# A change to a kernel

A Trainium2 kernel in raw Bass. Each change is traced through the code before it is run; then its result is given, and at the end why.

## The inputs

From the reference program:

~~~python
kernel_name = 'mk_gps_d1_gnn_r8_19b7ab'
~~~

The reference program's inputs, by name, type and shape:

~~~text
x: float32 [2500, 256]
src: int32 [42500]
dst: int32 [42500]
edge_attr_18: float32 [42500, 18]
edge_attr_256: float32 [42500, 256]
edge_attr_54: float32 [42500, 54]
L0_gnn_w_f1a: float32 [54, 64]
L0_gnn_w_f1b: float32 [64, 256]
L0_gnn_w_f2a: float32 [18, 64]
L0_gnn_w_f2b: float32 [64, 256]
L0_gnn_c1_wl: float32 [256, 256]
L0_gnn_c1_bl: float32 [256]
L0_gnn_c1_wr: float32 [256, 256]
L0_gnn_c2_wl: float32 [256, 256]
L0_gnn_c2_bl: float32 [256]
L0_gnn_c2_wr: float32 [256, 256]
L0_gnn_lin1_w: float32 [256, 256]
L0_gnn_lin1_b: float32 [256]
L0_gnn_lin2_w: float32 [256, 256]
L0_gnn_lin2_b: float32 [256]
L0_gnn_cat_w: float32 [512, 256]
L0_gnn_cat_b: float32 [256]
L0_gnn_gn_w: float32 [256]
L0_gnn_gn_b: float32 [256]
L0_gnn_gn_ms: float32 [256]
L0_mix_wq: float32 [256, 256]
L0_mix_bq: float32 [256]
L0_mix_wk: float32 [256, 256]
L0_mix_bk: float32 [256]
L0_mix_wv: float32 [256, 256]
L0_mix_bv: float32 [256]
L0_mix_wo: float32 [256, 256]
L0_mix_bo: float32 [256]
L0_ffn_W_gat: float32 [256, 16]
L0_ffn_att_src: float32 [4, 4]
L0_ffn_att_dst: float32 [4, 4]
L0_ffn_b_gat: float32 [16]
L0_ffn_ln_gamma: float32 [16]
L0_ffn_ln_beta: float32 [16]
L0_ffn_W1: float32 [4, 256, 512]
L0_ffn_b1: float32 [4, 512]
L0_ffn_W2: float32 [4, 512, 256]
L0_ffn_b2: float32 [4, 256]
L0_ffn_edge_index: int32 [2, 131072]
~~~

## The kernel

This version passes the check below. Parts that the changes do not touch are left out, as marked.

~~~python
from contextlib import ExitStack
import numpy as np
import concourse.bass as bass
from concourse import mybir
ALU = mybir.AluOpType
ACT = mybir.ActivationFunctionType
F32 = mybir.dt.float32
BF16 = mybir.dt.bfloat16
I32 = mybir.dt.int32
F22 = mybir.dt.float32r
AX = mybir.AxisListType.X
RMAX = bass.bass_isa.ReduceOp.max
P = 128
N = 2500
C = 256
NB = 125
T = N // NB
NW = 500
NC = N // NW
BW = NW // NB
E1 = 42500
CT = 7
CH = P * CT
NCH = 48
WIN = 64
NWIN = NCH
LAST = -(-(E1 - (NCH - 1) * CH) // CT)
DEPTH = 3
KV = 4
FT = 4
IDX = 6
AHEAD = 2
MIXER = 8 * NC
FOLDS = 5
BY_POOL = (1,)
BY_SCALAR = (0, 2, 3)
BY_VECTOR = (4,)
AFFINE = (3, 4)
KV_LAG = 3
E2 = 131072
EC = E2 // P
HEADS, NEXP = 4, 4
HE = HEADS * NEXP
TS = HE + HEADS
TD = 2 * HEADS
G = 8
ROUNDS = 12
LEAD = 3
STEPS = NC * (NEXP - 1)
DW = 500
DH = N // DW
QUADS = (6, 5, 6, 5)
SAFE = 16.0
SORT_BLOCKS = (0, 5, 5, 5, 0)
SORTED = sum(SORT_BLOCKS)
EVEN = 72
TAIL = 8 * SORTED - EVEN
KCAP = EC + 4 * G
LOWER = 32
UPPER = -(-N // LOWER)
RCOLS = 4 * sum(QUADS)
CCOLS = RCOLS * ROUNDS
HID = 512
HM = HID // P
HALF = NW // 2
MAGIC = 12582912.0
EPS = 1e-5
class Steps:
    def __init__(self, eng, sem):
        self.eng, self.sem, self.base, self.k = eng, sem, 0, 0
    def did(self, ins):
        ins.then_inc(self.sem, 1)
        self.k += 1
    def settle(self):
        self.eng.wait_ge(self.sem, self.base + self.k)
    def then(self, ins):
        self.did(ins)
        self.settle()
    def restart(self, base):
        self.base, self.k = base, 0
def build(nc, x, src, dst, ea54, ea256, edges, wf1aT, wf1b, wlrT, lin, catw, vecs,
          wkv, bkv, wq, wo, wgat, atts, attd, bgat, lng, lnb,
          w1, b1, w2, b2, out):
    with ExitStack() as ctx:
        def sb(name, shape, dt=F32):
            return ctx.enter_context(nc.sbuf_tensor(name, shape, dt))
        def sem(name):
            return ctx.enter_context(nc.semaphore(name))
        psum = ctx.enter_context(nc.psum_tensor("psum", [P, 8, 512], F32))
        bank = [psum[:, i, :] for i in range(8)]
        xn_rows_d = nc.dram_tensor("xn_rows", [N, C], F32).ap()
        source_rows_d = nc.dram_tensor("source_rows", [N, TS], F32).ap()
        dest_rows_d = nc.dram_tensor("dest_rows", [N, TD], F32).ap()
        tails_d = nc.dram_tensor("tails", [2 * P, TAIL], F32).ap()
        counts_d = nc.dram_tensor("counts", [UPPER, LOWER], F32).ap()
        segment_maxima_d = nc.dram_tensor("segment_maxima", [N, HEADS], F32).ap()
# ... lines 97 to 112 left out
        NCOL = 14
# ... lines 114 to 121 left out
        celli = sb("celli", [P, 8], I32)
# ... lines 123 to 133 left out
        kbuf = shared[:, 0:KCAP]
# ... lines 135 to 144 left out
        TU = 2 * DH * TS + DW
        values = [parts[:, TU * i:TU * i + 2 * DH * TS].rearrange("p (k d v) -> p k d v", k=2, d=DH) for i in range(2)]
        digit = [parts[:, TU * i + 2 * DH * TS:TU * i + TU] for i in range(2)]
        LOW = 20608
        low = sb("low", [P, LOW])
        HIGH = 13440
        high = sb("high", [P, HIGH])
        def cut(buf, off, *shape, dt=None):
            n = int(np.prod(shape))
            v = buf[:, off:off + n]
            if dt is not None:
                v = v.bitcast(dt)
                if dt == BF16:
                    shape = shape[:-1] + (shape[-1] * 2,)
            if len(shape) == 1:
                return v
            names = "abcd"[:len(shape)]
            return v.rearrange(f"p ({' '.join(names)}) -> p {' '.join(names)}",
                               **{c: s for c, s in zip(names[1:], shape[1:])})
        HTW = N + WIN
# ... lines 165 to 189 left out
        Y = cut(low, 0, T, NEXP, C)
# ... lines 191 to 206 left out
        HT = cut(high, o, 2, N)
        o += T * C
        L = cut(high, o, 4, NW); o += 4 * NW
        KEYS = HIGH - EC
# ... lines 211 to 216 left out
        tab = cut(high, o, T, 24); o += T * 24
        td = cut(high, o, T, TD); o += T * TD
        b2b = cut(high, o, NEXP * C); o += NEXP * C
        key_int = cut(high, o, G, dt=I32); o += G
        dest_int = cut(high, o, G, dt=I32); o += G
        index = [cut(high, o + 2 * G * i, 2, G, dt=I32) for i in range(2)]; o += 4 * G
        digits = [cut(high, o + 2 * G * i, 2, G) for i in range(2)]; o += 4 * G
        lower_digit = cut(high, o, G); o += G
        sources = [cut(high, o + G * TS * i, G, TS) for i in range(2)]; o += 2 * G * TS
        dests = [cut(high, o + G * TD * i, G, TD) for i in range(2)]; o += 2 * G * TD
# ... lines 227 to 234 left out
        wg = cut(high, o, 2, 24); o += 48
        attb = cut(high, o, 2 * HE); o += 2 * HE
        logit_ends = cut(high, o, 16); o += 16
        logit_ends_all = cut(high, o, 16); o += 16
        GATS = o
        assert GATS <= KEYS
        o = 4096
        ssrc = cut(high, o, EC, dt=I32); o += EC
        sdst = cut(high, o, EC, dt=I32); o += EC
        sidx = cut(high, o, 1, dt=I32); o += 1
        sdf = cut(high, o, 1); o += 1
        srow = cut(high, o, TS); o += TS
        srel = cut(high, o, HEADS); o += HEADS
        segment_max = cut(high, o, T, HEADS); o += T * HEADS
        o = 4096
        hid = cut(high, o, HM, NW); o += HM * NW
        upper_hot = [cut(high, o + i * 12 * UPPER, 6, UPPER, 2, dt=BF16) for i in range(2)]; o += 24 * UPPER
        lower_hot = [cut(high, o + i * 12 * LOWER, 6, LOWER, 2, dt=BF16) for i in range(2)]; o += 24 * LOWER
        assert o <= 4096 + T * C, o
        o = GATS
        zeros = cut(high, o, DW); o += DW
        assert o <= HIGH, o
        o = 0
        agg = cut(high, o, T, TS); o += T * TS
        f1 = cut(high, o, T, HE); o += T * HE
        f2 = cut(high, o, T, HE); o += T * HE
        vsum = cut(high, o, DW); o += DW
        node_counts = cut(high, o, T); o += T
        scores = cut(high, o, T, 4); o += T * 4
# ... lines 264 to 269 left out
        def col(i, mm):
            return cols[:, 2 * i + mm:2 * i + mm + 1]
# ... lines 272 to 277 left out
        vector_steps_second_half = sem("vector_steps_second_half")
        waits_passed = sem("waits_passed")
        scalar_steps = sem("scalar_steps")
        folds_multiplied = sem("folds_multiplied")
# ... lines 282 to 351 left out
        logits_reduced = sem("logits_reduced")
        tables_ready = sem("tables_ready")
        tails_sorted = sem("tails_sorted")
        tails_stored = sem("tails_stored")
        tails_loaded = sem("tails_loaded")
        rounds_counted = sem("rounds_counted")
        tables_stored = sem("tables_stored")
        span_compared = sem("span_compared")
        slow_edges_loaded = sem("slow_edges_loaded")
        slow_vector_steps = sem("slow_vector_steps")
        slow_sources_ready = sem("slow_sources_ready")
        slow_sources_gathered = sem("slow_sources_gathered")
        slow_maxima_by_partition = sem("slow_maxima_by_partition")
# ... lines 365 to 367 left out
        last_source_loaded = sem("last_source_loaded")
        round_indices_ready = sem("round_indices_ready")
        round_gathered = [sem(f"round_gathered{i}") for i in range(2)]
        logits_ready = sem("logits_ready")
        exponents_ready = sem("exponents_ready")
# ... lines 373 to 399 left out
        ROWS = (slice(0, 112), slice(112, NB))
        def normalised(eng, g):
            if g in BY_POOL:
                eng.wait_ge(rows_normalised_by_pool, BW * (BY_POOL.index(g) + 1))
            elif g in BY_SCALAR:
                eng.wait_ge(rows_normalised_by_scalar, BW * (BY_SCALAR.index(g) + 1))
            else:
                eng.wait_ge(rows_normalised, BW * (BY_VECTOR.index(g) + 1))
        def over(v, *shape):
            return v.unsqueeze(len(shape) - 1).broadcast_to(shape)
        @block.sync
        def _(sp):
# ... lines 412 to 463 left out
            for i in range(2):
                sp.dma_start(tails_d[P * i:P * i + P, :], kbuf[:, EVEN:EVEN + TAIL]).then_inc(tails_stored, 16)
            sp.wait_ge(tails_stored, 32)
            skewed = bass.AP(tails_d.tensor, 0, [[TAIL, P], [2 * TAIL + 1, TAIL]])
            sp.dma_start(tail, skewed, allow_slow_non_contiguous=True).then_inc(tails_loaded, 16)
            sp.wait_ge(cat_taken, 2 * NC + 2)
            sp.dma_start(wg[:, :, 0:HE], wgat.rearrange("(k p) n -> p k n", p=P)).then_inc(gat_vectors_loaded, 16)
            sp.dma_start(attb[:, 0:HE], atts.partition_broadcast(P)).then_inc(gat_vectors_loaded, 16)
            sp.dma_start(attb[:, HE:2 * HE], attd.partition_broadcast(P)).then_inc(gat_vectors_loaded, 16)
            for i, v in enumerate((bgat, lng, lnb)):
                sp.dma_start(bgb[:, HE * i:HE * i + HE], v.partition_broadcast(P)).then_inc(gat_vectors_loaded, 16)
            sp.dma_start(b2b, b2.rearrange("e c -> (e c)").partition_broadcast(P)).then_inc(gat_vectors_loaded, 16)
            sp.wait_ge(tables_ready, 1)
            for b in ROWS:
                sp.dma_start(source_rows_d.rearrange("(t p) c -> p t c", p=NB)[b], tab[b, :, 0:TS]).then_inc(tables_stored, 16)
            sp.wait_ge(span_compared, 1)
            wide = sp.value_load(celli[0:1, 3:4], min_val=0, max_val=1)
            with sp.If(wide):
                sp.dma_start(ssrc, edges[0].rearrange("(p c) -> p c", p=P)).then_inc(slow_edges_loaded, 16)
                sp.dma_start(sdst, edges[1].rearrange("(p c) -> p c", p=P)).then_inc(slow_edges_loaded, 16)
                sp.wait_ge(slow_maxima_reduced, 1)
                sp.dma_start(segment_maxima_d.rearrange("n h -> (n h)").unsqueeze(0), max_reduced[0:1, :]).then_inc(slow_maxima_stored, 16)
                sp.wait_ge(slow_maxima_stored, 16)
                sp.dma_start(segment_max[0:NB], segment_maxima_d.rearrange("(t p) h -> p t h", p=NB)).then_inc(slow_maxima_loaded, 16)
            sp.wait_ge(tables_ready, 2)
            for b in ROWS:
                sp.dma_start(dest_rows_d.rearrange("(t p) c -> p t c", p=NB)[b], td[b]).then_inc(tables_stored, 16)
            sp.wait_ge(tables_stored, 64)
            sp.dma_start(last[:, 0:TS], source_rows_d[N - 1, :].partition_broadcast(P)).then_inc(last_source_loaded, 16)
            for e in range(2, NEXP):
                sp.wait_ge(expert_multiplied, 1 + NC * (e - 1))
                sp.dma_start(W1s[e % 2], w1[e].rearrange("(k p) n -> p k n", p=P)).then_inc(expert_weights_loaded[e % 2], 16)
                sp.dma_start(W2s[e % 2], w2[e].rearrange("(k p) n -> p k n", p=P)).then_inc(expert_weights_loaded[e % 2], 16)
            sp.wait_ge(counts_taken, 1)
# ... lines 498 to 507 left out
        def _(pool):
# ... lines 509 to 525 left out
            with pool.Fori(0, npass) as p:
                def gather(i, j, rows):
                    pool.wait_ge(indices_loaded[j], (p * (NCH // IDX) + i) * 16 + 16)
                    for h, tiles in enumerate((range(0, 4), range(4, CT))):
                        pool.wait_ge(messages_summed, p * (2 * NCH) + i * (2 * IDX) + (2 * j + h + 1))
                        pool.sem_inc(waits_passed, 1)
                        for t in tiles:
                            pool.indirect_dma_start(
                                gath[j % DEPTH][0:rows, t, :], None, xn_rows_d,
                                bass.IndirectOffsetOnAxis(ap=srci[0:rows, j, t:t + 1], axis=0)
                            ).then_inc(sources_gathered[j % DEPTH][h], 16)
# ... lines 537 to 552 left out
                for mm in range(2):
                    v = HT[:, mm, NW * g:NW * g + NW]
                    pool.tensor_scalar(v, v, col(CA, mm), col(CBB, mm),
                                       ALU.mult, ALU.add).then_inc(graphnorm_applied_by_pool, 1)
            pool.wait_ge(logits_reduced, 1)
            pool.partition_all_reduce(logit_ends_all[:, 0:9], logit_ends[:, 0:9], P, RMAX).then_inc(reduced_over_partitions, 1)
            pool.wait_ge(span_compared, 1)
            wide = pool.value_load(celli[0:1, 3:4], min_val=0, max_val=1)
            with pool.If(wide):
                pool.wait_ge(tables_stored, 32)
                with pool.Fori(0, EC) as c:
                    pool.wait_ge(slow_sources_ready, c + 1)
                    pool.sem_inc(waits_passed, 1)
                    pool.indirect_dma_start(srow, None, source_rows_d,
                                            bass.IndirectOffsetOnAxis(ap=sidx, axis=0)).then_inc(slow_sources_gathered, 16)
                pool.wait_ge(slow_maxima_by_partition, 1)
                pool.partition_all_reduce(max_reduced, max_table_flat, P, RMAX).then_inc(slow_maxima_reduced, 1)
            pool.wait_ge(tables_stored, 64)
            pool.wait_ge(rounds_counted, 1)
            rem = pool.value_load(celli[0:1, 2:3], min_val=1, max_val=(EC - G * ROUNDS) // G + 1)
            def gathers(r, b):
                pool.wait_ge(round_indices_ready, r + 1)
                pool.sem_inc(waits_passed, 1)
                for t in range(G):
                    pool.indirect_dma_start(sources[b][:, t, :], None, source_rows_d,
                                            bass.IndirectOffsetOnAxis(ap=index[b][:, 0, t:t + 1], axis=0)).then_inc(round_gathered[b], 16)
                    pool.indirect_dma_start(dests[b][:, t, :], None, dest_rows_d,
                                            bass.IndirectOffsetOnAxis(ap=index[b][:, 1, t:t + 1], axis=0)).then_inc(round_gathered[b], 16)
            for r in range(ROUNDS):
                gathers(r, r % 2)
            with pool.Fori(0, rem) as r:
                gathers(r + ROUNDS, ROUNDS % 2)
            with pool.Fori(0, NC - 1) as n:
                for h in range(2):
                    pool.wait_ge(last_expert_taken, n * 2 + (h + 1))
                    v = Y[0:NB, bass.ds(n * BW + 2 * h, 2), NEXP - 1, :]
                    pool.tensor_tensor(v, v, b2b[0:NB, C * (NEXP - 1):].unsqueeze(1).broadcast_to((NB, 2, C)),
                                       ALU.add).then_inc(last_expert_biased, 1)
        @block.tensor
        def _(pe):
            pe.wait_ge(constants_made, 1)
            def turn_rows(rows, g, used, banks):
                for k in range(2):
                    u = used + 2 * g + k
                    if 2 * g + k >= len(banks):
                        pe.wait_ge(transposes_copied, u - len(banks) + 1)
                    for b in range(BW):
                        ins = pe.transpose(banks[(2 * g + k) % len(banks)][:, NB * b:NB * b + NB],
                                           rows[0:NB, BW * g + b, P * k:P * k + P], ident[0:NB, 0:NB])
                    ins.then_inc(rows_transposed, 1)
            def turn_group(g):
                normalised(pe, g)
                turn_rows(rows_n, g, 0, bank[0:4])
            turn_group(0)
            pe.wait_ge(weights_loaded[0], 16 * 2)
            def kv_sum(t):
                pe.wait_ge(k_feature_ready, t + 1)
                for c in range(2):
                    ins = pe.matmul(bank[6 + c][:, 0:C], rows_n[0:NB, t, P * c:P * c + P], kexp[0:NB, t % KV, :],
                                    start=(t == 0), stop=(t == T - 1))
                ins.then_inc(kv_summed, 1)
# ... lines 614 to 642 left out
            def fold(p, w):
                if w:
                    pe.wait_ge(folds_copied, p * 4 + w)
                else:
                    pe.wait_ge(key_sums_taken, 2)
                    pe.wait_ge(mix_taken, p * (2 * NC) + 2)
                for mm in range(2):
                    for k in range(2):
                        ins = pe.matmul(bank[7][:, C * mm:C * mm + C], wlr[w][k][:, P * mm:P * mm + P],
                                        linw[:, w // 2, k, :], start=(k == 0), stop=(k == 1))
                ins.then_inc(folds_multiplied, 1)
            def fold_biases(p):
                pe.wait_ge(folds_copied, p * 4 + 4)
                for b in range(2):
                    for mm in range(2):
                        for k in range(2):
                            ins = pe.matmul(bank[7][:, 2 * b + mm:1 + 2 * b + mm], linw[:, b, k, P * mm:P * mm + P],
                                            col(CBL1 + b, k), start=(k == 0), stop=(k == 1))
                ins.then_inc(biases_multiplied, 1)
# ... lines 662 to 690 left out
            def job(p, c):
                if c < FOLDS - 1:
                    fold(p, c)
                elif c == FOLDS - 1:
                    fold_biases(p)
                elif c < FOLDS + MIXER:
                    mixer(p, c - FOLDS)
# ... lines 698 to 701 left out
            def filters(q, use, j, h):
                if h == 0:
                    pe.wait_ge(features_loaded[j % 2], use * 32 + 32)
                pe.wait_ge(messages_ready, q * 2 + (h + 1))
                for t, r, slot in (((0, 0, 0), (2, 64, 0), (1, 0, 1), (3, 64, 1)),
                                   ((4, 0, 3), (5, 64, 2), (6, 64, 3)))[h]:
                    s = t + h
                    ins = pe.matmul(bank[2 + s // 2][:, C * (s % 2):C * (s % 2) + C],
                                    feat[j % 2][r:r + 54, slot, :], wf[r:r + 54, :], start=True, stop=True)
                ins.then_inc(filters_multiplied, 1)
            def sums(q, j, h):
                if h == 0:
                    pe.wait_ge(window_copied, q + 1)
                    pe.wait_ge(windows_selected, q + 1)
                pe.wait_ge(messages_ready, q * 2 + (h + 3))
                for t in (range(0, 4), range(4, CT))[h]:
                    g = slice(WIN * (t % 2), WIN * (t % 2) + WIN)
                    ins = pe.matmul(bank[j % 2][g, :], sel[j % 2][:, t, :], msgs[j % DEPTH][:, t, :],
                                    start=(t < 2), stop=(t >= CT - 2), skip_group_check=True)
                ins.then_inc(messages_summed, 1)
            def turn_window(v, w):
                pe.wait_ge(window_copied, v + 3)
                pe.wait_ge(window_added, v + 2)
                for f in range(4):
                    ins = pe.matmul(bank[6][:, WIN * f:WIN * f + WIN], wsum[w % 2][:, P * f:P * f + P], both[:, :],
                                    start=True, stop=True)
                ins.then_inc(window_transposed, 1)
# ... lines 729 to 740 left out
            with pe.Fori(0, NC) as n:
# ... lines 742 to 746 left out
                pe.wait_ge(window_added, npass * NWIN + 2)
                pe.sem_inc(waits_passed, 1)
                for u in range(4):
                    for k in range(2):
# ... lines 751 to 761 left out
            def turn_back(g):
                if g in AFFINE:
                    pe.wait_ge(graphnorm_applied_by_pool, 2 * (AFFINE.index(g) + 1))
                else:
                    pe.wait_ge(graphnorm_applied, g + 1)
                for t in range(BW * g, BW * g + BW):
                    if t >= 4:
                        pe.wait_ge(sum_rows_ready, t - 3)
                    for k in range(2):
                        ins = pe.transpose(bank[t % 4][0:NB, P * k:P * k + P], HT[:, k, NB * t:NB * t + NB],
                                           ident[:, :])
                    ins.then_inc(sum_transposed, 1)
            def table(g):
                pe.wait_ge(transposes_copied, 2 * NC + 2 * g + 2)
                for t in range(BW * g, BW * g + BW):
                    for k in range(2):
                        ins = pe.matmul(bank[4][0:NB, 24 * t:24 * t + 24], xT[:, k, NB * t:NB * t + NB], wg[:, k, :],
                                        start=(k == 0), stop=(k == 1))
                return ins
# ... lines 781 to 795 left out
            def tile_sums(r, i):
                pe.wait_ge(outer_ready, r * G + (i + 1))
                for k in range(2):
                    ins = pe.matmul(bank[6][0:DH * TS, 0:DW], values[i % 2][:, k].rearrange("p d v -> p (d v)"),
                                    digit[i % 2], start=False, stop=True, skip_group_check=True)
                ins.then_inc(outer_summed, 1)
            def quarter(r, k):
                pe.wait_ge(counts_ready, r * 4 + (k + 1))
                for t in range(QUADS[k]):
                    ins = pe.matmul(bank[7][:, 0:4 * UPPER], lower_hot[k % 2][:, t].rearrange("p a s -> p (a s)"),
                                    upper_hot[k % 2][:, t].rearrange("p a s -> p (a s)"),
                                    start=False, stop=True, skip_group_check=True)
                ins.then_inc(counts_summed, 1)
                tile_sums(r, 2 * k)
                tile_sums(r, 2 * k + 1)
            def hidden(e, n, r, part):
                for mm in part:
                    pe.wait_ge(hidden_ready, r * HM + (mm + 1))
                    for k in range(2):
                        ins = pe.matmul(bank[mm][:, 0:NW], W1s[e % 2][:, k, P * mm:P * mm + P],
                                        xT[:, k, bass.ds(n * NW, NW)], start=(k == 0), stop=(k == 1))
                    ins.then_inc(hidden_multiplied, 1)
            def results(e, r, part):
                for k in part:
                    pe.wait_ge(hidden_ready, r * HM + (k + 5))
                    for b in range(BW):
                        ins = pe.matmul(bank[4 + b // 2][0:NB, C * (b % 2):C * (b % 2) + C], hid[:, k, NB * b:NB * b + NB],
                                        W2s[e % 2][:, k, :], start=(k == 0 and b % 2 == 0), stop=(k == HM - 1),
                                        skip_group_check=True)
                    if k == HM - 1:
                        ins.then_inc(expert_multiplied, 1)
# ... lines 827 to 839 left out
                    quarter(r - LEAD, 2)
                results(e, r, (2, 3))
                if with_round:
                    quarter(r - LEAD, 3)
            pe.wait_ge(expert_weights_loaded[0], 32)
            pe.wait_ge(sum_rows_ready, T)
            hidden(0, 0, 0, range(HM))
            table(NC - 2)
            table(NC - 1).then_inc(tables_multiplied, 1)
            pe.wait_ge(sums_cleared, 1)
            pe.matmul(bank[6][0:DH * TS, 0:DW], zeros[:, 0:DH * TS], zeros, start=True, stop=True,
                      skip_group_check=True)
            pe.matmul(bank[7][:, 0:4 * UPPER], zeros[:, 0:P], zeros[:, 0:4 * UPPER], start=True, stop=True,
                      skip_group_check=True)
            pe.wait_ge(tables_ready, 1)
            pe.wait_ge(expert_taken, 1)
            results(0, 0, range(HM))
            for e in range(NEXP - 1):
                if e:
# ... lines 859 to 869 left out
            ins.then_inc(counts_added, 1)
            pe.wait_ge(rounds_counted, 1)
            rem = pe.value_load(celli[0:1, 2:3], min_val=1, max_val=(EC - G * ROUNDS) // G + 1)
            with pe.Fori(0, rem) as i:
# ... lines 874 to 893 left out
            for h in range(2):
                for k in range(HM):
                    pe.wait_ge(hidden_ready, (NC - 1 + STEPS) * HM + (k + 5))
                    for b in range(2):
                        ins = pe.matmul(bank[4 + h][0:NB, C * b:C * b + C], hid[:, k, NB * (2 * h + b):NB * (2 * h + b) + NB],
# ... lines 899 to 902 left out
        def _(act):
# ... lines 904 to 921 left out
            def deviation(k, g):
                b = slice(BW * g, BW * g + BW)
                act.wait_ge(stats_ready, NC * k + g + 1)
                act.activation(sd[0:NB, b], mv[0:NB, b, 1], ACT.Sqrt, bias=epsc[0:NB, :]).then_inc(deviation_ready, 1)
            def turned(g, used, banks):
                for k in range(2):
                    act.wait_ge(rows_transposed, used + 2 * g + k + 1)
                    act.copy(xT[:, k, NW * g:NW * g + NW],
                             banks[(2 * g + k) % len(banks)][:, 0:NW]).then_inc(transposes_copied, 1)
            def normalise_group(k, g, out_rows):
                act.wait_ge(scale_ready, NC * k + g + 1)
                for t in range(BW * g, BW * g + BW):
                    act.activation(out_rows[0:NB, t, :], x_rows[0:NB, t, :], ACT.Identity, bias=sd[0:NB, t:t + 1],
                                   scale=rs[0:NB, t:t + 1]).then_inc(rows_normalised_by_scalar, 1)
            def key_exponent(t):
                act.wait_ge(kv_taken, t + 1)
                act.activation(kexp[0:NB, t % KV, :], kraw[0:NB, t % KV, :], ACT.Exp)
                act.activation(kraw[0:NB, t % KV, :], kraw[0:NB, t % KV, :], ACT.Relu).then_inc(k_exponent, 1)
# ... lines 940 to 953 left out
            def copy_fold(p, w):
                act.wait_ge(folds_multiplied, p * 4 + (w + 1))
                act.copy(folded[:, w, :, :].rearrange("p a b -> p (a b)"), bank[7]).then_inc(folds_copied, 1)
# ... lines 957 to 985 left out
            def square(p, c, h):
                ts = (slice(0, 4), slice(4, CT))[h]
                act.wait_ge(first_messages_ready, (p * NCH + c) * 2 + (h + 1))
                act.activation(gate[c % DEPTH][:, ts, :], gate[c % DEPTH][:, ts, :], ACT.Square).then_inc(gates_squared, 1)
            def copy_window(p, w, b):
                act.wait_ge(messages_summed, p * (2 * NCH) + 2 * (w + 1 + DEPTH))
                act.wait_ge(window_transposed, p * NWIN + (w + 1))
                act.copy(wsum[b], bank[b]).then_inc(window_copied, 1)
# ... lines 994 to 1036 left out
            def exponents(r):
                act.wait_ge(logits_ready, r + 1)
                act.activation(weighted[:, :, HE:TS], edge_logit, ACT.Exp).then_inc(exponents_ready, 1)
            def gelus(e, r):
                act.wait_ge(expert_multiplied, r + 1)
                for mm in range(HM):
                    act.wait_ge(hidden_multiplied, r * HM + (mm + 1))
                    act.activation(hid[:, mm, :], bank[mm][:, 0:NW],
                                   ACT.Gelu, bias=b1c[:, e * HM + mm:e * HM + mm + 1]).then_inc(hidden_ready, 1)
            for s in range(STEPS):
                gelus(s // NC, s)
# ... lines 1048 to 1053 left out
            def last_gelus(n):
                gelus(NEXP - 1, STEPS + n)
            def last_results(n):
                act.wait_ge(expert_multiplied, STEPS + n + 2)
                for h in range(2):
                    act.copy(Y[0:NB, n * BW + 2 * h:n * BW + 2 * h + 2, NEXP - 1, :],
                             bank[4 + h][0:NB, :].rearrange("p (b c) -> p b c", b=2)).then_inc(last_expert_taken, 1)
            act.wait_ge(rounds_counted, 1)
            rem = act.value_load(celli[0:1, 2:3], min_val=1, max_val=(EC - G * ROUNDS) // G + 1)
            with act.If(rem - 1):
                with act.Fori(1, rem) as r:
                    exponents(r + ROUNDS)
            act.wait_ge(outer_summed, rem * G + (G * ROUNDS + 2))
            act.copy(vsum[0:DH * TS, :], bank[6][0:DH * TS, 0:DW]).then_inc(value_sums_copied, 1)
            last_gelus(0)
            act.wait_ge(last_arguments, 2)
# ... lines 1070 to 1082 left out
        def _(dve):
# ... lines 1084 to 1095 left out
            def measure(rows, g):
                for t in range(BW * g, BW * g + BW):
                    st.did(dve.bn_stats(stats[0:NB, t, :], rows[0:NB, t, :]))
                st.settle()
                for t in range(BW * g, BW * g + BW):
                    ins = dve.bn_aggr(mv[0:NB, t, :], stats[0:NB, t, :])
                ins.then_inc(stats_ready, 1)
            def scale(k, g):
                b = slice(BW * g, BW * g + BW)
                dve.wait_ge(deviation_ready, NC * k + g + 1)
                if (g < NC - 1) if k else (g in BY_SCALAR):
                    st.then(dve.reciprocal(rs[0:NB, b], sd[0:NB, b]))
                    STT(sd[0:NB, b], mv[0:NB, b, 0], -1.0, rs[0:NB, b], ALU.mult, ALU.mult).then_inc(scale_ready, 1)
                else:
                    dve.reciprocal(rs[0:NB, b], sd[0:NB, b]).then_inc(scale_ready, 1)
            def normalise(rows, out_rows, k, g):
                scale(k, g)
                dve.wait_ge(scale_ready, NC * k + g + 1)
                for t in range(BW * g, BW * g + BW):
                    TS1(out_rows[0:NB, t, :], rows[0:NB, t, :], mv[0:NB, t, 0:1], rs[0:NB, t:t + 1],
                        ALU.subtract, ALU.mult).then_inc(rows_normalised, 1)
            def take_keys(t):
                dve.wait_ge(weights_loaded[0], 16 * 2)
                dve.wait_ge(kv_multiplied, t + 1)
                if t >= KV:
                    dve.wait_ge(kv_summed, t - KV + 1)
                TT(kraw[0:NB, t % KV, :], bank[4 + t % 2][0:NB, 0:C], bkv_s[0:NB, 0:C], ALU.add).then_inc(kv_taken, 1)
# ... lines 1123 to 1131 left out
            def window_ends(part):
                if part == 0:
                    dve.wait_ge(destinations_loaded, 16)
                    st.then(dve.tensor_copy(nrel[:, :, :], nrel[:, :, :].bitcast(I32)))
                    st.did(dve.tensor_reduce(small[:, 0:NWIN], nrel_w, AX, ALU.min))
                else:
                    dve.tensor_reduce(small[:, NWIN:2 * NWIN], nrel_w, AX, ALU.max)
                    st.settle()
                    dve.tensor_scalar(small[:, 0:NWIN], small[:, 0:NWIN], -1.0, None, ALU.mult).then_inc(windows_measured, 1)
# ... lines 1141 to 1156 left out
            def key_map(t):
                dve.wait_ge(k_exponent, t + 1)
                STT(kexp[0:NB, t % KV, :], kexp[0:NB, t % KV, :], 1.0, kraw[0:NB, t % KV, :],
                    ALU.min, ALU.add).then_inc(k_feature_ready, 1)
                dve.wait_ge(k_feature_ready, t + 1)
                if t:
                    dve.wait_ge(keys_summed, t)
                    TT(key_sum[0:NB, :], key_sum[0:NB, :], kexp[0:NB, t % KV, :], ALU.add).then_inc(keys_summed, 1)
                else:
                    dve.tensor_copy(key_sum[0:NB, :], kexp[0:NB, 0, :]).then_inc(keys_summed, 1)
# ... lines 1167 to 1177 left out
            def select(p, c):
                dve.wait_ge(messages_summed, p * (2 * NCH) + (2 * c + 4))
                STT(sel[c % 2], nrel[:, c, :].unsqueeze(2).broadcast_to((P, CT, WIN)), -1.0,
                    iota[:, 0:WIN].unsqueeze(1).broadcast_to((P, CT, WIN)), ALU.mult, ALU.is_equal).then_inc(windows_selected, 1)
# ... lines 1182 to 1194 left out
            def take_biases(p):
                dve.wait_ge(biases_multiplied, p + 1)
                TT(fbias[:, :], bank[7][:, 0:4], cols[:, 2 * CLB1:2 * CLB1 + 4], ALU.add).then_inc(biases_folded, 1)
            def mixer(p, i):
                n, k = divmod(i, 8)
                m = p * NC + n
                if k < 2:
                    dve.wait_ge(q_exponent, m * 2 + (k + 1))
                    STT(q_feature[k], q_feature[k], 1.0, bank[7][:, 0:NW], ALU.min, ALU.add).then_inc(q_feature_ready, 1)
                elif k in (2, 4):
                    c = k // 2 - 1
# ... lines 1206 to 1212 left out
            def second_half(i):
                c = i % 8 // 2 - 1
                dve.reciprocal(att[:, c, HALF:NW], att[:, c, HALF:NW]).then_inc(normaliser_inverted, 1)
# ... lines 1216 to 1222 left out
                def filtered(h):
                    dve.wait_ge(sources_gathered[d][h], use * (16 * (4, CT - 4)[h]))
                    dve.wait_ge(filters_multiplied, q * 2 + (h + 5))
                    TT(banks[h], banks[h], gath[d][:, halves[h], :], ALU.mult).then_inc(sources_filtered, 1)
                def first(h):
                    dve.wait_ge(sources_filtered, q * 2 + (h + 1))
                    TT(gath[d][:, halves[h], :], banks[h], gate[d][:, halves[h], :], ALU.mult).then_inc(first_messages_ready, 1)
                def second(h):
                    dve.wait_ge(gates_squared, q * 2 + (h + 1))
                    TT(gate[d][:, halves[h], :], banks[h], gate[d][:, halves[h], :], ALU.mult).then_inc(messages_ready, 1)
# ... lines 1233 to 1245 left out
            def add_window(p, c, w):
                v = p * NWIN + c
                if c == 0:
                    dve.wait_ge(rows_cleared, NC)
                dve.wait_ge(window_transposed, v + 3)
                dve.wait_ge(window_added, v + 2)
                dve.sem_inc(waits_passed, 1)
                at = dve.value_load(basei[0:1, bass.ds(c, 1)], min_val=0, max_val=N)
                TT(hT[:, :, bass.ds(at, WIN)], hT[:, :, bass.ds(at, WIN)],
                   bank[6][:, 0:4 * WIN].rearrange("p (f w) -> p f w", f=4), ALU.add).then_inc(window_added, 1)
# ... lines 1256 to 1274 left out
            def sort_step(st, s):
                st.did(dve.max(srt[:, :], ekey))
                st.settle()
                dve.sem_inc(waits_passed, 1)
                st.did(dve.match_replace(ekey, srt[:, :], ekey, 0.0))
                st.then(dve.tensor_copy(kbuf[:, bass.ds(s * 8, 8)], srt[:, :]))
                dve.sem_inc(waits_passed, 1)
            def leaky(n):
                for u in range(4):
                    dve.wait_ge(dense_biased, n * 4 + (u + 5))
                    STT(L[:, u, :], L[:, u, :], 0.1, L[:, u, :], ALU.mult, ALU.max).then_inc(dense_leaky, 1)
            def measure_features(n):
                for mm in range(2):
                    dve.wait_ge(cat_taken, n * 2 + (mm + 3))
                    st.did(dve.bn_stats(gstat[:, mm, bass.ds(n, 1), :].rearrange("p o s -> p (o s)"),
                                        HT[:, mm, bass.ds(n * NW, NW)]))
# ... lines 1291 to 1296 left out
            A, B = cnt_a[:, 0:EC], cnt_b[:, 0:EC]
# ... lines 1298 to 1320 left out
            st.then(dve.tensor_copy(celli[:, 1:2], cellf[:, 1:2]))
            dve.sem_inc(waits_passed, 1)
            srem = dve.value_load(celli[0:1, 1:2], min_val=1, max_val=EC // 8 - SORTED)
            measure_features(0)
# ... lines 1325 to 1337 left out
            sort_steps, st = st, Steps(dve, vector_steps_second_half)
            dve.sem_inc(waits_passed, 1)
            for mm in range(2):
                st.did(dve.bn_aggr(gmv[:, mm, :], gstat[:, mm, :, :]))
# ... lines 1342 to 1384 left out
            sort_steps.settle()
            dve.sem_inc(waits_passed, 1)
            dve.memset(zeros, 0.0).then_inc(sums_cleared, 1)
            dve.wait_ge(tails_loaded, 16)
# ... lines 1389 to 1391 left out
            for s in range(TAIL // 8):
                dve.sem_inc(waits_passed, 1)
                st.then(dve.max(srt[:, :], tail))
                dve.sem_inc(waits_passed, 1)
                st.did(dve.match_replace(tail, srt[:, :], tail, 0.0))
                st.then(dve.tensor_copy(kbuf[:, EVEN + 8 * s:EVEN + 8 * s + 8], srt[:, :]))
            dve.wait_ge(tables_multiplied, 1)
            dve.tensor_copy(tab[0:NB], bank[4][0:NB, 0:24 * T].rearrange("p (t c) -> p t c", t=T)).then_inc(tables_ready, 1)
            dve.wait_ge(tables_ready, 1)
            st.then(dve.memset(logit_ends, -3e38))
            st.did(dve.tensor_copy(logit_ends[:, 8:9], small[:, 1:2]))
            st.did(dve.tensor_reduce(logit_ends[0:NB, 0:4], tab[0:NB, :, HE:TS].rearrange("p t h -> p h t"), AX, ALU.max))
            st.then(dve.tensor_reduce(logit_ends[0:NB, 4:8], tab[0:NB, :, HE:TS].rearrange("p t h -> p h t"), AX, ALU.min))
            TS1(logit_ends[0:NB, 4:8], logit_ends[0:NB, 4:8], -1.0, None, ALU.mult).then_inc(logits_reduced, 1)
            st.did(dve.tensor_copy(td[0:NB, :, 0:4], tab[0:NB, :, TS:24]))
            dve.wait_ge(reduced_over_partitions, 3)
            st.then(TT(td[0:NB, :, 4:8], tab[0:NB, :, TS:24],
                       logit_ends_all[0:NB, 0:4].unsqueeze(1).broadcast_to((NB, T, 4)), ALU.add))
            st.then(TT(logit_ends[:, 12:16], logit_ends_all[:, 0:4], logit_ends_all[:, 4:8], ALU.add))
            st.then(dve.tensor_reduce(cellf[:, 3:4], logit_ends[:, 12:16], AX, ALU.max))
            st.then(TS1(cellf[:, 3:4], cellf[:, 3:4], SAFE, None, ALU.is_gt))
            dve.tensor_copy(celli[:, 3:4], cellf[:, 3:4]).then_inc(span_compared, 1)
            dve.wait_ge(span_compared, 1)
            dve.sem_inc(waits_passed, 1)
            wide = dve.value_load(celli[0:1, 3:4], min_val=0, max_val=1)
            with dve.If(wide):
# ... lines 1418 to 1441 left out
                slow_steps.then(TT(segment_max[0:NB], segment_max[0:NB], logit_ends_all[0:NB, 4:8].unsqueeze(1).broadcast_to((NB, T, 4)), ALU.subtract))
                slow_steps.then(TT(segment_max[0:NB], segment_max[0:NB], tab[0:NB, :, HE:TS], ALU.max))
                slow_steps.then(TT(td[0:NB, :, 4:8], tab[0:NB, :, TS:24], segment_max[0:NB], ALU.add))
            STT(td[0:NB, :, 4:8], td[0:NB, :, 4:8], 0.2, td[0:NB, :, 4:8], ALU.mult, ALU.max).then_inc(tables_ready, 1)
            dve.wait_ge(tables_ready, 2)
            st.then(TS1(cellf[:, 5:6], logit_ends_all[:, 8:9], 1.0 / G, (EVEN - G * ROUNDS + 3.5) / G, ALU.mult, ALU.add))
            st.then(TS1(cellf[:, 5:6], cellf[:, 5:6], MAGIC, None, ALU.add))
            st.then(TS1(cellf[:, 5:6], cellf[:, 5:6], -MAGIC, 3.0, ALU.add, ALU.max))
            st.then(TT(cellf[:, 5:6], cellf[:, 5:6], cellf[:, 4:5], ALU.max))
            dve.tensor_copy(celli[:, 2:3], cellf[:, 5:6]).then_inc(rounds_counted, 1)
            dve.wait_ge(rounds_counted, 1)
            dve.sem_inc(waits_passed, 1)
            rem = dve.value_load(celli[0:1, 2:3], min_val=1, max_val=(EC - G * ROUNDS) // G + 1)
            def prepare(r, b):
                index_b, digits_b = index[b], digits[b]
                st.then(TS1(key_int, kbuf[:, bass.ds(r * G, G)], -1.0, None, ALU.add))
                st.did(TS1(index_b[:, 0], key_int, 4095, None, ALU.bitwise_and))
                st.then(TS1(dest_int, key_int, 12, None, ALU.arith_shift_right))
                st.did(TS1(index_b[:, 0], index_b[:, 0], float(N - 1), None, ALU.min))
                st.did(TS1(digits_b[:, 0], dest_int, 0.5, 1.0 / DW, ALU.add, ALU.mult))
                st.then(TS1(index_b[:, 1], dest_int, 0.0, None, ALU.max))
                st.then(TS1(digits_b[:, 0], digits_b[:, 0], -0.5, MAGIC, ALU.add, ALU.add))
                st.then(TS1(digits_b[:, 0], digits_b[:, 0], -MAGIC, None, ALU.add))
                STT(digits_b[:, 1], digits_b[:, 0], -float(DW), dest_int, ALU.mult, ALU.add).then_inc(round_indices_ready, 1)
            def logits(r, b, use):
                dve.wait_ge(round_gathered[b], use * (32 * G))
                st.then(TT(edge_logit, sources[b][:, :, HE:TS], dests[b][:, :, 0:4], ALU.add))
                st.then(STT(edge_logit, edge_logit, 0.2, edge_logit, ALU.mult, ALU.max))
                TT(edge_logit, edge_logit, dests[b][:, :, 4:8], ALU.subtract).then_inc(logits_ready, 1)
            def weigh(r, b, following, first=False):
                dve.wait_ge(round_indices_ready, r + 1)
                if not first:
                    dve.wait_ge(outer_ready, r * G)
                st.did(TT(upper_digit_hot, over(digits[b][:, 0], P, G, DH), iota[:, 0:DH].unsqueeze(1).broadcast_to((P, G, DH)), ALU.is_equal))
                st.did(dve.tensor_copy(lower_digit, digits[b][:, 1]))
                dve.wait_ge(exponents_ready, r + 1)
                st.then(TT(weighted[:, :, 0:HE].rearrange("p t (h e) -> p t h e", h=HEADS),
# ... lines 1479 to 1484 left out
            def tile(r, i):
                dve.wait_ge(outer_summed, r * G + (i + 1))
                TS1(digit[i % 2], iota[:, :], lower_digit[:, i:i + 1], None, ALU.is_equal)
                TT(values[i % 2], upper_digit_hot[:, i:i + 1, :].unsqueeze(3).broadcast_to((P, 2, DH, TS)),
                   weighted_parts[:, i, :, :].unsqueeze(2).broadcast_to((P, 2, DH, TS)), ALU.mult).then_inc(outer_ready, 1)
            def quarter(r, k):
                dve.wait_ge(counts_summed, r * 4 + (k + 1))
                q = QUADS[k]
                for buf, of, d in ((upper_hot[k % 2], cnt_upper, UPPER), (lower_hot[k % 2], cnt_lower, LOWER)):
                    quads = of[:, bass.ds(r * RCOLS + 4 * sum(QUADS[:k]), 4 * q)].rearrange("p (q s) -> p q s", s=4)
                    ins = TT(buf[:, 0:q], quads.unsqueeze(2).broadcast_to((P, q, d, 4)),
                             digit_quads[:, 0:d, :].unsqueeze(1).broadcast_to((P, q, d, 4)), ALU.is_equal)
                ins.then_inc(counts_ready, 1)
                tile(r, 2 * k)
                tile(r, 2 * k + 1)
            prepare(0, 0)
            prepare(1, 1)
            R = slice(0, NB)
            per_round = 15
            def take(e, n):
                r = n + e * NC
                dve.wait_ge(expert_multiplied, r + 2)
                TT(Y[0:NB, bass.ds(n * BW, BW), e, :], psum[0:NB, 4:6, :].rearrange("p b (t c) -> p (b t) c", c=C),
                   b2b[0:NB, C * e:C * e + C].unsqueeze(1).broadcast_to((NB, BW, C)), ALU.add).then_inc(expert_taken, 1)
            take(0, 0)
            take(0, 1)
            dve.wait_ge(last_source_loaded, 16)
            st.did(TT(own_exp[R], tab[R, :, HE:TS], tab[R, :, TS:24], ALU.add))
            st.then(TT(last_exp[R], tab[R, :, TS:24], last[R, HE:TS].unsqueeze(1).broadcast_to((NB, T, 4)), ALU.add))
            st.did(STT(own_exp[R], own_exp[R], 0.2, own_exp[R], ALU.mult, ALU.max))
            st.then(STT(last_exp[R], last_exp[R], 0.2, last_exp[R], ALU.mult, ALU.max))
            st.did(TT(own_exp[R], own_exp[R], td[R, :, 4:8], ALU.subtract))
            TT(last_exp[R], last_exp[R], td[R, :, 4:8], ALU.subtract).then_inc(last_arguments, 1)
            for s in range(2, LEAD):
                take(0, s)
# ... lines 1520 to 1522 left out
            for r in range(ROUNDS):
# ... lines 1524 to 1528 left out
                take((r + LEAD) // NC, (r + LEAD) % NC)
            dve.wait_ge(counts_summed, 4 * ROUNDS + 2)
            dve.tensor_copy(pair_counts, bank[7][:, 0:4 * UPPER]).then_inc(counts_copied, 1)
            for t in range(2):
# ... lines 1533 to 1564 left out
            def by_value(i):
                return bgb[R, HE * i:HE * i + HE].unsqueeze(1).broadcast_to((NB, T, HE))
# ... lines 1567 to 1621 left out
def kernel(**a):
# ... lines 1623 to 1625 left out
    EP = NCH * CH
    def pad(v, fill):
        return np.concatenate([v, np.full((EP - E1,) + v.shape[1:], fill, v.dtype)])
# ... lines 1629 to 1654 left out
    aps = {k[3:]: nc.dram_tensor(k, v.shape, mybir.dt.from_np(v.dtype), kind="ExternalInput").ap()
           for k, v in arrays.items()}
    out = nc.dram_tensor("out_rows", (N, C), F32, kind="ExternalOutput").ap()
# ... lines 1658 to 1661 left out
~~~

## The check

Each version is built for the chip and then run in the instruction-level simulator with its race detector on. The run must end, and the outputs must be finite and agree with the reference within bounds. A version can fail by a data race, a semaphore race, a deadlock, NaN or inf, wrong values, a read of memory that it has not written, or a refusal by the build. The simulator fills memory that was never written with NaN and refuses most reads of bytes that still belong to an earlier tile.

## Change 1, to the kernel above

~~~diff
--- before.py
+++ after.py
@@ -556,6 +556,12 @@
                                        ALU.mult, ALU.add).then_inc(graphnorm_applied_by_pool, 1)
             pool.wait_ge(logits_reduced, 1)
             pool.partition_all_reduce(logit_ends_all[:, 0:9], logit_ends[:, 0:9], P, RMAX).then_inc(reduced_over_partitions, 1)
+            pool.wait_ge(tables_stored, 32)
+            pool.wait_ge(round_indices_ready, 1)
+            pool.sem_inc(waits_passed, 1)
+            for t in range(G):
+                pool.indirect_dma_start(sources[0][:, t, :], None, source_rows_d,
+                                        bass.IndirectOffsetOnAxis(ap=index[0][:, 0, t:t + 1], axis=0)).then_inc(round_gathered[0], 16)
             pool.wait_ge(span_compared, 1)
             wide = pool.value_load(celli[0:1, 3:4], min_val=0, max_val=1)
             with pool.If(wide):
@@ -568,8 +574,9 @@
                 pool.wait_ge(slow_maxima_by_partition, 1)
                 pool.partition_all_reduce(max_reduced, max_table_flat, P, RMAX).then_inc(slow_maxima_reduced, 1)
             pool.wait_ge(tables_stored, 64)
-            pool.wait_ge(rounds_counted, 1)
-            rem = pool.value_load(celli[0:1, 2:3], min_val=1, max_val=(EC - G * ROUNDS) // G + 1)
+            for t in range(G):
+                pool.indirect_dma_start(dests[0][:, t, :], None, dest_rows_d,
+                                        bass.IndirectOffsetOnAxis(ap=index[0][:, 1, t:t + 1], axis=0)).then_inc(round_gathered[0], 16)
             def gathers(r, b):
                 pool.wait_ge(round_indices_ready, r + 1)
                 pool.sem_inc(waits_passed, 1)
@@ -578,8 +585,10 @@
                                             bass.IndirectOffsetOnAxis(ap=index[b][:, 0, t:t + 1], axis=0)).then_inc(round_gathered[b], 16)
                     pool.indirect_dma_start(dests[b][:, t, :], None, dest_rows_d,
                                             bass.IndirectOffsetOnAxis(ap=index[b][:, 1, t:t + 1], axis=0)).then_inc(round_gathered[b], 16)
-            for r in range(ROUNDS):
+            for r in range(1, ROUNDS):
                 gathers(r, r % 2)
+            pool.wait_ge(rounds_counted, 1)
+            rem = pool.value_load(celli[0:1, 2:3], min_val=1, max_val=(EC - G * ROUNDS) // G + 1)
             with pool.Fori(0, rem) as r:
                 gathers(r + ROUNDS, ROUNDS % 2)
             with pool.Fori(0, NC - 1) as n:
@@ -843,9 +852,10 @@
                     quarter(r - LEAD, 3)
             pe.wait_ge(expert_weights_loaded[0], 32)
             pe.wait_ge(sum_rows_ready, T)
-            hidden(0, 0, 0, range(HM))
+            hidden(0, 0, 0, (0, 1))
             table(NC - 2)
             table(NC - 1).then_inc(tables_multiplied, 1)
+            hidden(0, 0, 0, (2, 3))
             pe.wait_ge(sums_cleared, 1)
             pe.matmul(bank[6][0:DH * TS, 0:DW], zeros[:, 0:DH * TS], zeros, start=True, stop=True,
                       skip_group_check=True)
@@ -1395,6 +1405,19 @@
                 dve.sem_inc(waits_passed, 1)
                 st.did(dve.match_replace(tail, srt[:, :], tail, 0.0))
                 st.then(dve.tensor_copy(kbuf[:, EVEN + 8 * s:EVEN + 8 * s + 8], srt[:, :]))
+            def prepare(r, b):
+                index_b, digits_b = index[b], digits[b]
+                st.then(TS1(key_int, kbuf[:, bass.ds(r * G, G)], -1.0, None, ALU.add))
+                st.did(TS1(index_b[:, 0], key_int, 4095, None, ALU.bitwise_and))
+                st.then(TS1(dest_int, key_int, 12, None, ALU.arith_shift_right))
+                st.did(TS1(index_b[:, 0], index_b[:, 0], float(N - 1), None, ALU.min))
+                st.did(TS1(digits_b[:, 0], dest_int, 0.5, 1.0 / DW, ALU.add, ALU.mult))
+                st.then(TS1(index_b[:, 1], dest_int, 0.0, None, ALU.max))
+                st.then(TS1(digits_b[:, 0], digits_b[:, 0], -0.5, MAGIC, ALU.add, ALU.add))
+                st.then(TS1(digits_b[:, 0], digits_b[:, 0], -MAGIC, None, ALU.add))
+                STT(digits_b[:, 1], digits_b[:, 0], -float(DW), dest_int, ALU.mult, ALU.add).then_inc(round_indices_ready, 1)
+            prepare(0, 0)
+            prepare(1, 1)
             dve.wait_ge(tables_multiplied, 1)
             dve.tensor_copy(tab[0:NB], bank[4][0:NB, 0:24 * T].rearrange("p (t c) -> p t c", t=T)).then_inc(tables_ready, 1)
             dve.wait_ge(tables_ready, 1)
@@ -1452,17 +1475,6 @@
             dve.wait_ge(rounds_counted, 1)
             dve.sem_inc(waits_passed, 1)
             rem = dve.value_load(celli[0:1, 2:3], min_val=1, max_val=(EC - G * ROUNDS) // G + 1)
-            def prepare(r, b):
-                index_b, digits_b = index[b], digits[b]
-                st.then(TS1(key_int, kbuf[:, bass.ds(r * G, G)], -1.0, None, ALU.add))
-                st.did(TS1(index_b[:, 0], key_int, 4095, None, ALU.bitwise_and))
-                st.then(TS1(dest_int, key_int, 12, None, ALU.arith_shift_right))
-                st.did(TS1(index_b[:, 0], index_b[:, 0], float(N - 1), None, ALU.min))
-                st.did(TS1(digits_b[:, 0], dest_int, 0.5, 1.0 / DW, ALU.add, ALU.mult))
-                st.then(TS1(index_b[:, 1], dest_int, 0.0, None, ALU.max))
-                st.then(TS1(digits_b[:, 0], digits_b[:, 0], -0.5, MAGIC, ALU.add, ALU.add))
-                st.then(TS1(digits_b[:, 0], digits_b[:, 0], -MAGIC, None, ALU.add))
-                STT(digits_b[:, 1], digits_b[:, 0], -float(DW), dest_int, ALU.mult, ALU.add).then_inc(round_indices_ready, 1)
             def logits(r, b, use):
                 dve.wait_ge(round_gathered[b], use * (32 * G))
                 st.then(TT(edge_logit, sources[b][:, :, HE:TS], dests[b][:, :, 0:4], ALU.add))
@@ -1497,8 +1509,6 @@
                 ins.then_inc(counts_ready, 1)
                 tile(r, 2 * k)
                 tile(r, 2 * k + 1)
-            prepare(0, 0)
-            prepare(1, 1)
             R = slice(0, NB)
             per_round = 15
             def take(e, n):
~~~

### Trace

1. The hunks, in order:
   - Pool, after the third `partition_all_reduce`: waits `tables_stored` 32 and `round_indices_ready` 1, then eight gathers into `sources[0]` from `source_rows_d`, on `round_gathered[0]`.
   - Pool, after `tables_stored` 64: the `rounds_counted` wait and `rem` load are removed; eight gathers into `dests[0]`, on the same semaphore.
   - Pool: the loop becomes `range(1, ROUNDS)`; the wait and `rem` load follow it.
   - PE: `hidden(0,0,0)` is split; parts 0 and 1 (banks 0, 1) precede the tables (bank 4), parts 2 and 3 (banks 2, 3) follow.
   - DVE: `prepare` with its two calls moves from after `rounds_counted` to directly after the tail sort. Touches `kbuf`, `key_int`, `dest_int`, `index`, `digits`.

2. Moved `prepare`: are the keys final? `prepare(0,0)` reads `kbuf[:, 0:8]` and `prepare(1,1)` reads `kbuf[:, 8:16]`. The tail sort writes only `kbuf[:, EVEN + 8*s ...]`, columns 72 to 119, for s = 0..5 (TAIL = 120 - 72 = 48). Columns 0 to 15 come from the earlier sort, and `sort_steps.settle()` precedes. The operands, dtypes and engine are unchanged. `TS1` is already in use above this point, and `MAGIC` and `DW` are module constants.

3. Do `index`, `digits`, `key_int` and `dest_int` overlay something still live? They are cut in `high` along with `tab` and `wg`. The offset is set among omitted lines, so exact bytes cannot be formed. `wg` is loaded after `cat_taken, 2 * NC + 2`, which marks the end of the older use of this area. DVE itself waits for `cat_taken` up to n*2+mm+3 in `measure_features`, reaching 2*NC+2 at n = 4, mm = 1, before the aggregation that precedes the tail sort. The `4096` overlays (`ssrc`, `hid`, the hots) end by 4096 + T*C. Nothing printed shows a conflict.

4. Step counting on `st`: `prepare` performs eight counted steps each time plus one `round_indices_ready`. Moving both calls earlier shifts later settle values consistently, since `k` is counted in trace order and the slow branch prints `slow_steps`. By the loop the total is as before. Inside `prepare`, the `key_int` write settles before its readers, and the `digits` chain is settled before the final STT.

5. PE split: does bank order or a wait break? Parts 0 and 1 wait `hidden_ready` 1 and 2, parts 2 and 3 wait 3 and 4. `results(0,0,...)` waits from 5, so the first four come from elsewhere and do not depend on parts 2 and 3. `table` writes bank 4 columns only; banks 2 and 3 were freed by `sum_rows_ready, T` before the split. `tables_multiplied` is now reached earlier. Scalar takes `hidden_multiplied` in the order mm = 0..3, which still holds. Order closes it.

6. Deadlock on Pool: can the new waits starve DVE? DVE needs `reduced_over_partitions, 3`, which Pool increments before the new waits. `round_indices_ready` 1 is made before DVE even reaches `tables_multiplied`. `tables_stored` 32 needs `tables_ready, 1`, also before the reduction. No cycle. `rounds_counted` after round 11: round 2 needs `round_indices_ready` 3, which DVE raises only after its own `rounds_counted`, so the later load is satisfiable, and `celli[0:1, 2:3]` is still ordered by the wait.

7. `round_gathered[0]`: round 0 adds 8*16 for sources and 8*16 for dests, 256 in all, equal to `use * (32 * G)` with G = 8 and use = 1. The next user of slot 0 is round 2, whose indices come after DVE has started the rounds; `weigh` is partly omitted. Round 1 uses slot 1. Counts agree. The dests gather reads `index[0][:, 1]`, covered by the `round_indices_ready` wait, and `dest_rows_d`, covered by 64.

8. `tables_stored` 32: does 32 mean that both source-row stores have landed? SP issues two stores of `tab` after `tables_ready, 1` (16 + 16). It then waits `span_compared, 1` and, if `wide` is 0, goes to `sp.wait_ge(tables_ready, 2)` and issues two stores of `td`, `.then_inc(tables_stored, 16)` each. No `wait_ge(tables_stored, 32)` on SP stands between them. The four stores share one semaphore, with a full total of 64.

9. Is the third store ordered after Pool's wait passes? `tables_ready` 2 comes from DVE after `span_compared`, which needs `reduced_over_partitions, 3`. Pool raises that before the new wait, not after it. DVE then needs only its own steps before `tables_ready` 2. So in the narrow case SP may issue the `td` stores while Pool still sits at `tables_stored, 32`. One admissible sequence: first `tab` store landed, 16; second `tab` store partly landed, say 8; `td` stores contribute 8; the value is 32 and Pool goes on with rows of `source_rows_d` unwritten.

10. Does being on one queue save it? The Trainium skill's DMA page states that completion is not FIFO per issuing engine, and that two DMAs in flight sharing a semaphore can let a wait pass on the later one's early increments. Row split also matters: `ROWS` gives 112 and 13 partitions, so the second store uses fewer engines than the first (13 against 16 by that page's divisor rule), and SP posts the remainder at once.

11. Why was 32 sound before? The only earlier use was inside `pool.If(wide)`. There `tables_ready` 2 on DVE follows the slow branch, which uses slow gathers and `segment_max`. SP's own wide branch also waits `slow_maxima_reduced`, which Pool raises after its 32 wait. That holds the `td` stores back. The new wait sits outside the branch, so that chain is missing whenever `wide` is 0. With `wide` = 1 the chain still covers the new wait too. The `tables_stored, 64` waits remain sound, being the full total.

12. Weighing: the moved `prepare`, the PE split and the Pool counts hold on printed lines. The new wait for `tables_stored` 32 can be met by increments of either the source or the dest stores. In the narrow case nothing orders the latter after it. The race on `source_rows_d` bytes is the consequence, but the ambiguous wait comes first. The forecast is a semaphore race on `tables_stored`; in the narrow case a pass would require the detector to treat one queue's stores as completing in order, against what step 10 cites.

Verdict before the run: it fails with a semaphore race (chance of passing: 15 in 100).

### Result

The version failed with a semaphore race.

~~~text
SemaphoreRace: SP (I-352) increments semaphore 206:tables_stored from 32 to 48 and is not ordered after Pool (I-844)'s wait for it >= 32, which can be met by SP (I-329) (incremented it to 16), SP (I-330) (incremented it to 32) and also by SP (I-330) (incremented it to 32) and this update: on hardware the wait may pass after either.
~~~

## Trying a fix

Step 9 of the trace found it, with steps 8, 10 and 11. I-844 is Pool's new `tables_stored` 32 wait, I-329 and I-330 are the `tab` stores, and I-352, from 32 to 48, is a `td` store. SP must see both `tab` stores landed before issuing it.

~~~diff
--- before.py
+++ after.py
@@ -486,4 +486,5 @@
                 sp.wait_ge(slow_maxima_stored, 16)
                 sp.dma_start(segment_max[0:NB], segment_maxima_d.rearrange("(t p) h -> p t h", p=NB)).then_inc(slow_maxima_loaded, 16)
+            sp.wait_ge(tables_stored, 32)
             sp.wait_ge(tables_ready, 2)
             for b in ROWS:
~~~

With SP's own wait, each `td` increment is ordered after both increments that Pool's wait for 32 counts, with `wide` 0 or 1, so only the `tab` stores can satisfy it. The full counts of 64 stay, and no cycle appears, since the `tab` stores need only `tables_ready` 1. What remains is a hidden second fault: the early `prepare` writes or the early gathers into `sources[0]` meeting bytes placed by left-out lines. Chance of passing: 85 in 100.

The patched version passed the check.

The run confirms that the patched version, which was not run on a chip, passes the whole check; the earlier `prepare` and the PE split were not tested alone. The patch is a cure. It gives up overlap of the `td` stores with `tab` stores still landing. "SP must see both `tab` stores landed" is too strong: a separate semaphore for the `td` stores would also do. "`tab` stores need only `tables_ready` 1" omits SP's earlier waits, such as `cat_taken`.

## Why change 1 failed

An increment that a `wait_ge` did not count is safe when it is ordered after the wait or after the increments that the wait counted. The Trainium skill's DMA page adds that completion is not FIFO per issuing engine.

On a chip, part of the count could come from a `td` store while a `tab` store is still landing, and the gathers would read stale `source_rows_d`; harm is possible by that page, not run.

Before the change the wait for 32 stood only under `wide`, where SP's `slow_maxima_reduced` wait held the `td` stores back.

The trace in hindsight. The trace's forecast was right. Steps 8 and 9 decided it, and step 10 supplied the DMA rule. Recounted: 2 × 16 = 32, 4 × 16 = 64; 16 + 8 + 8 = 32; 8 × 16 × 2 = 256 = 32 × 8; TAIL = 8 × 15 - 72 = 48.

Step 3 rested on left-out offsets, so step 12 says too much where it has the moved `prepare` "hold on printed lines". The pass of the patched version showed no clash there, but does not supply the offsets. `ssrc` and `hid` both start at 4096, before the change too. The trace did not check whether the PE split, which puts `hidden` parts 2 and 3 after `tables_multiplied`, lets `hid` writes meet the slow branch's loads. The lines that would decide it are partly left out. The first run settles the doubt in step 12: the detector does not take one queue's stores as completing in order.

To carry over. When a wait for a partial total of a DMA semaphore is added, or is moved or copied out of a branch, check whether later DMAs on that semaphore can be issued before the wait passes and before the DMAs that it counts have landed; here the branch alone had held them back.
